# A change to a kernel

A Trainium2 kernel in raw Bass. Each change is traced through the code before it is run; then its result is given, and at the end why.

## The inputs

From the reference program:

~~~python
kernel_name = 'mk_adj_ffn_d1_adj_r2_80bec1'
~~~

The reference program's inputs, by name, type and shape:

~~~text
x: float32 [2048, 512]
adj: float32 [2048, 2048]
L0_gnn_adj_scaling_factor: float32 []
L0_gnn_weight: float32 [512, 512]
L0_gnn_wgt_alpha: float32 []
L0_gnn_act_alpha: float32 []
L0_gnn_act_alpha2: float32 []
L0_ffn_Wr: float32 [512, 16]
L0_ffn_br: float32 [16]
L0_ffn_W1: float32 [16, 512, 512]
L0_ffn_b1: float32 [16, 512]
L0_ffn_g1: float32 [16, 512]
L0_ffn_be1: float32 [16, 512]
L0_ffn_W2: float32 [16, 512, 512]
L0_ffn_b2: float32 [16, 512]
~~~

## The kernel

This version passes the check below. Parts that the changes do not touch are left out, as marked.

~~~python
from contextlib import ExitStack
from itertools import product
import numpy as np
import concourse.bass as bass
from concourse import mybir
ALU = mybir.AluOpType
ACT = mybir.ActivationFunctionType
F32 = mybir.dt.float32
F32R = mybir.dt.float32r
I32 = mybir.dt.int32
AX_X = mybir.AxisListType.X
P = 128
N = 2048
D = 512
E = 16
T = N // P
C = D // P
TOP = 2
SLOTS = (TOP * N - E) // P + E
SLOTS += SLOTS % 2
TAB = SLOTS + 6
# ... lines 22 to 24 left out
TQ = 4
STEPS = T // 2
WINDOWS = 2 * (T - TQ)
ROW = D + E
PAGES = 16
BATCHES = ((0, 4), (4, 4), (8, 3), (11, 3), (14, 2))
# ... lines 31 to 41 left out
    return (routed_after(t) + 3) // 2
PICK_IN = (6, 12, 18)
# ... lines 44 to 53 stand in the diff
BIAS_OUT_IN, WEIGHTS_IN = 6, 10
LN_EPS = 1e-5
MAGIC = 1.5 * 2.0 ** 23
PAGE_MAGIC = P * MAGIC
N_ACT = 15.0
# ... lines 59 to 66 stand in the diff
    _at += _w
CONSTS = _at
FIRST_CONSTS = COLS["neg_half"][1]
X_LOADS = ((0, 2), (2, 2), (4, 4), (8, 4), (12, 4))
AHEAD = 6
def constants():
    k = np.zeros((P, CONSTS), np.float32)
    p = np.arange(P)
    def put(name, v):
        a, b = COLS[name]
        k[:, a:b] = v
# ... lines 78 to 80 left out
    put("minus_row", -p[None, :])
    put("iota_page", P * np.arange(E * PAGES)[None, :])
    put("iota_slot_1", np.arange(TAB)[None, :] + 1)
    put("iota_e", np.tile(np.arange(E), TOP * TQ)[None, :])
    put("token_1", P * np.arange(T)[None, :] + p[:, None] + 1)
    mine = np.stack([p // PAGES, p // PAGES + E // 2], 1)
    before = np.arange(E)[None, None, :] < mine[:, :, None]
# ... lines 88 to 97 stand in the diff
    put("neg_half", -0.5)
    put("minus_one", -1.0)
    return k
class Chain:
    def __init__(self, eng, sem):
        self.eng, self.sem = eng, sem
        self.base, self.n, self.i, self.per = 0, 0, None, 0
    def link(self, ins):
        self.need(self.mark(ins))
# ... lines 107 to 110 left out
    def need(self, at):
        self.eng.wait_ge(self.sem, at if self.i is None else self.i * self.per + at)
    def enter(self, i, per):
        self.base, self.n, self.i, self.per = self.base + self.n, 0, i, per
# ... lines 115 to 117 left out
def gnn_moe_program(nc, x, adj_steps, gnn_w, scalars, wr, br, w1, b1, g1, be1, w2, b2, consts, xn_rows, bias_dram, out):
    with ExitStack() as ctx:
        usable = nc.sbuf_usable_end
        first = (nc.sbuf_base + 31) // 32 * 32
        where = [first]
        def place(name, shape, dt):
            size = int(np.prod(shape[1:])) * 4
            t = nc.alloc_sbuf_tensor_at(name, shape, dt, offset=where[0])
            where[0] += (size + 31) // 32 * 32
            assert where[0] <= usable, (name, where[0], usable)
            return t
        def sem(name):
            return ctx.enter_context(nc.semaphore(name))
        k_sb = place("k_sb", [P, CONSTS], F32)
        sc = place("sc", [P, 4], F32)
        g1_sb = place("g1_sb", [P, E * C], F32)
        be1_sb = place("be1_sb", [P, E * C], F32)
        br_sb = place("br_sb", [P, E], F32)
        wr_sb = place("wr_sb", [P, C * E], F32)
        bias_hi = place("bias_hi", [P, D], F32R)
        bias_lo = place("bias_lo", [P, D], F32R)
        two_rows = place("two_rows", [P, P], F32R)
        w_raw = place("w_raw", [P, 2, 2, C * D], F32)
# ... lines 141 to 143 left out
        x_st = place("x_st", [P, 2, 6], F32)
# ... lines 145 to 153 left out
        so_far = place("so_far", [P, T + 1, E], F32R)
        cand = place("cand", [P, TOP * TQ * E], F32)
        low = place("low", [P, TOP, TQ], F32)
# ... lines 157 to 160 left out
        scratch = place("scratch", [P, T, E], F32)
        tri_r = place("tri_r", [P, P], F32R)
# ... lines 163 to 169 stand in the diff
        words_f = place("words_f", [P, SLOTS // 2], F32)
        sel = place("sel", [P, 2, TAB], F32R)
        dumps = place("dumps", [P, TAB], F32)
        pages_f = place("pages_f", [P, 2, E], F32)
        picks = place("picks", [P, 5, E], F32)
        pl = place("pl", [P, 16], F32)
        used_i = place("used_i", [P, 1], I32)
# ... lines 177 to 188 left out
        end_adj = where[0]
        w_int = place("w_int", [P, C * D], F32R)
        x_sb = place("x_sb", [P, T, D], F32)
        hits_at = where[0]
# ... lines 193 to 211 stand in the diff
        g_sb = place("g_sb", [P, 2, D], F32)
        gt_hi = place("gt_hi", [P, 2, D], F32R)
        gt_lo = place("gt_lo", [P, 2, D], F32R)
        y_sb = place("y_sb", [P, 2, D], F32)
        idx_s = place("idx_s", [P, 3], I32)
# ... lines 217 to 220 left out
        where[0] = hits_at
        hit_sets = [(place("hit_val0", [P, 2 * TQ, E * PAGES], F32R), place("hit_row0", [P, 2 * TQ, P], F32R))]
        assert where[0] <= end_hits
        where[0] = xq_at
        hit_sets.append((place("hit_val1", [P, 2 * TQ, E * PAGES], F32R), place("hit_row1", [P, 2 * TQ, P], F32R)))
        assert where[0] <= end_adj
        ps = ctx.enter_context(nc.psum_tensor("ps", [P, 8, D], F32))
        def const(name):
            a, b = COLS[name]
            return k_sb[:, a:b]
# ... lines 231 to 261 left out
        acc_read = sem("acc_read")
# ... lines 263 to 266 left out
        xn_t_ok = sem("xn_t_ok")
        router_mm = sem("router_mm")
        logits_ok = sem("logits_ok")
        mid_out = [sem(f"mid_out{i}") for i in range(2)]
# ... lines 271 to 277 left out
        gates_out = sem("gates_out")
# ... lines 279 to 286 left out
        table_mm = sem("table_mm")
        tab_ok = sem("tab_ok")
# ... lines 289 to 294 left out
        raw_in = [sem(f"raw{n}_in") for n in (1, 2)]
        split_hi = [sem(f"split{n}_hi") for n in (1, 2)]
        split_lo = [sem(f"split{n}_lo") for n in (1, 2)]
# ... lines 298 to 304 left out
        rows_ok = sem("rows_ok")
# ... lines 306 to 311 left out
        g_hi_ok = sem("g_hi_ok")
        g_lo_ok = sem("g_lo_ok")
# ... lines 314 to 319 stand in the diff
        def side_bank(i):
            return ps[:, 4 + i, :]
        def norm_bank(t):
            return ps[:, 6 + t % 2, :]
# ... lines 324 to 333 stand in the diff
            return ps[:, 2 + par, :]
        def ht_ps(par):
            return ps[:, 4 + par, :]
        def y_ps(par):
            return ps[:, 6 + par, :]
        def load_plan(eng, j):
            return eng.value_load(plan[0:1, bass.ds(j, 1)], min_val=0, max_val=2 ** 24 - 1)
# ... lines 341 to 347 left out
        def _(sp):
            sp.dma_start(sc[:, :], scalars).then_inc(scalars_in, 16)
            sp.dma_start(gw_raw[:, :], gnn_w).then_inc(gw_in, 16)
            sp.dma_start(k_sb[:, 0:FIRST_CONSTS], consts[:, 0:FIRST_CONSTS]).then_inc(consts_in, 16)
            def load_x(i):
                t0, n = X_LOADS[i]
                sp.dma_start(x_sb[:, t0:t0 + n, :].rearrange("p t d -> p (t d)"),
                             x[:, t0 * D:(t0 + n) * D]).then_inc(x_in[i], 16)
            def load_adj(n):
                return sp.dma_start(adj_raw[:, n % 2, :], adj_steps[n * P:(n + 1) * P, :]).then_inc(adj_in[n % 2], 16)
            def give_gates(b):
                t0, n = BATCHES[b]
                sp.wait_ge(dense_ok, b + 1)
# ... lines 361 to 381 left out
            def load_static(n, e):
                sp.wait_ge(raw_in[n], e * 48)
                sp.wait_ge(split_lo[n], e - 1)
                load_layer(n, e, slice(e * P, (e + 1) * P), e % 2, slice(e % 4 * D, (e % 4 + 1) * D))
            def store_biases():
                sp.wait_ge(bias_ok, 1)
                for n in range(2):
                    for h, half in enumerate((bias_hi, bias_lo)):
                        sp.dma_start(bias_dram[n, :, h, :], half[32 * n:32 * n + E, :].bitcast(F32)).then_inc(bias_out, 16)
            def first_weights(i):
                n, e, h = i // 2 % 2, i // 4, i % 2
                if not h:
                    if e:
                        sp.wait_ge(raw_in[n], e * 48)
                    load_bias(n, e, slice(e * D, (e + 1) * D))
                load_half(n, h, slice(e * P, (e + 1) * P), e)
            for n in range(2, STEPS + WINDOWS):
                sp.wait_ge(adj_lo_ok, n - 1)
# ... lines 400 to 403 left out
                if w == WEIGHTS_IN:
                    sp.wait_ge(bias_out, 64)
                    sp.wait_ge(bias_zero, 2)
                if WEIGHTS_IN <= w < WEIGHTS_IN + 8:
# ... lines 408 to 415 stand in the diff
            load_static(0, 2)
            with sp.Fori(1, E // 2 - 1) as j:
                for n, ahead in ((1, 0), (0, 1), (1, 1), (0, 2)):
                    sp.wait_ge(raw_in[n], j * 96 + 48 * ahead)
                    sp.sem_inc(sp_turn, 1)
                    sp.wait_ge(split_lo[n], j * 2 + (ahead - 1))
                    sp.sem_inc(sp_turn, 1)
# ... lines 423 to 427 left out
        def _(pool):
            own = Chain(pool, pool_own)
            pool.dma_start(g1_sb[:, :], g1).then_inc(small_in, 16)
            pool.dma_start(be1_sb[:, :], be1).then_inc(small_in, 16)
            pool.dma_start(br_sb[:, :], br).then_inc(small_in, 16)
            pool.dma_start(wr_sb[:, :], wr).then_inc(small_in, 16)
            neg_half = const("neg_half")
# ... lines 435 to 438 left out
            def x_scale(t):
                pool.wait_ge(x_var, t + 1)
                own.link(pool.tensor_tensor(x_pow[:, t:t + 1], x_pow[:, t:t + 1], neg_half, ALU.pow))
                pool.tensor_scalar(rstd[:, t, :], rstd[:, t, :], x_pow[:, t:t + 1], None, ALU.mult).then_inc(x_rstd, 1)
# ... lines 443 to 466 left out
            def last_rstd(t):
                pool.wait_ge(mid_ok, t + 1)
                own.link(pool.tensor_scalar(rstd[:, t, 1:2], mv[:, t, 1:2], LN_EPS, None, ALU.add))
                pool.tensor_tensor(rstd[:, t, 0:1], rstd[:, t, 1:2], neg_half, ALU.pow).then_inc(mid_rstd, 1)
            def dense_gates(b):
                t0, n = BATCHES[b]
# ... lines 473 to 477 left out
                pool.tensor_tensor(dense[:, tiles, :], dense[:, tiles, :], scratch[:, tiles, :], ALU.add).then_inc(dense_ok, 1)
            def row_hits(b, first, last):
                pool.wait_ge(placed_ok, b + 1)
                if b >= 2 and not first:
                    pool.wait_ge(table_mm, b - 1)
                for j in range(first, last):
                    ins = pool.tensor_scalar(hit_sets[b % 2][1][:, j, :], const("minus_row"),
# ... lines 485 to 501 stand in the diff
                    to[:, s % 2, :], None, xn_rows,
                    bass.IndirectOffsetOnAxis(ap=tok_i[:, s:s + 1], axis=0)).then_inc(landed[s % 2], 16)
            for i in range(2):
                pool.wait_ge(mid_out[i], 16 * T)
            pool.wait_ge(gates_out, 16 * len(BATCHES))
# ... lines 507 to 514 left out
            def slot_rstd(s, par):
                pool.wait_ge(h_var, s + 1)
                pool.tensor_tensor(h_rs[:, par, 0:1], h_rs[:, par, 2:3], neg_half, ALU.pow).then_inc(h_rstd, 1)
            def add_rows(at, par):
                pool.sem_inc(pool_turn, 1)
                pool.indirect_dma_start(
                    out, bass.IndirectOffsetOnAxis(ap=at, axis=0),
                    y_sb[:, par, :], None, compute_op=ALU.add).then_inc(scattered[par], 16)
# ... lines 523 to 525 left out
                pool.wait_ge(y_ok, s + 3)
                add_rows(scat_i[:, s:s + 1], s % 2)
            slot_rstd(0, 0)
# ... lines 529 to 538 stand in the diff
                    slot_rstd(s + 1, (s + 1) % 2)
                    fetch(s)
                    give(s - 1, (word & 1) if s % 2 else (earlier >> 1))
# ... lines 542 to 554 left out
            pool.tensor_copy(idx_s[:, :], scat_i[:, bass.ds(rest * 2 + 1, 3)]).then_inc(idx_ok, 1)
# ... lines 556 to 566 left out
        def _(act):
# ... lines 568 to 572 left out
            def scale_x(t):
# ... lines 574 to 576 left out
                act.activation(xq[:, t % 2, :], x_sb[:, t, :], ACT.Identity, scale=rstd[:, t, 0:1],
                               bias=rstd[:, t, 1:2]).then_inc(x_scaled, 1)
            def scale_w(c):
                act.activation(gw_raw[:, c * D:(c + 1) * D], gw_raw[:, c * D:(c + 1) * D], ACT.Identity,
                               scale=small[:, 20:21], bias=small[:, 21:22]).then_inc(w_scaled, 1)
# ... lines 582 to 589 left out
            def norm_xn(t):
# ... lines 591 to 594 left out
                act.activation(xn[:, t % 2, :], x_sb[:, t, :], ACT.Identity, scale=rstd[:, t, 0:1],
                               bias=rstd[:, t, 1:2]).then_inc(xn_ok, 1)
            def store_xn(t):
                act.dma_start(out[t * P:(t + 1) * P, :], x_sb[:, t, :]).then_inc(mid_out[t % 2], 16)
                act.wait_ge(xn_ok, t + 1)
                act.dma_start(xn_rows[t * P:(t + 1) * P, 0:D], xn[:, t % 2, :]).then_inc(mid_out[t % 2], 16)
            def finish_t(t):
                act.wait_ge(xn_tp, t + 1)
                act.activation(xn_t[:, t % 2, :], norm_bank(t), ACT.Copy).then_inc(xn_t_ok, 1)
# ... lines 604 to 623 left out
            act.wait_ge(tables_in, 16)
            def gate_exp(b):
# ... lines 626 to 631 stand in the diff
                if w == 4:
                    finish_t(2)
# ... lines 634 to 638 left out
                    if copied_in(t) == w and t != 2:
                        finish_t(t)
# ... lines 641 to 646 stand in the diff
            norm_xn(T - 2)
            store_xn(T - 2)
# ... lines 649 to 658 left out
            act.preload_act_table(ACT.Gelu)
            act.wait_ge(table_mm, 4)
# ... lines 661 to 666 stand in the diff
                act.activation(xt_hi[:, par, :], xt_ps(par), ACT.Copy).then_inc(x_hi_ok, 1)
            def gated(n, par, landed):
                act.wait_ge(mm2, n + 1)
                act.wait_ge(scattered[par], landed)
                act.activation(y_sb[:, par, :], y_ps(par), ACT.Copy, scale=gate[:, bass.ds(n + 1, 1)]).then_inc(y_ok, 1)
            def split_next(n, e, start):
                with act.If(start == 1):
                    at = bass.ds(((e + 1) & 1) * (C * D), C * D)
                    act.wait_ge(raw_in[n], e * 48 + 96)
                    act.activation(w_hi[:, n, at], w_raw[:, n, :, :].rearrange("p a n -> p (a n)")[:, at],
                                   ACT.Copy).then_inc(split_hi[n], 1)
            def slot_gate(s, par, e):
                rows = xg_first if isinstance(s, int) and s < 2 else xg
                act.activation(gate[:, s + 1:s + 2] if isinstance(s, int) else gate[:, bass.ds(s + 1, 1)],
                               rows[:, par, bass.ds(e + D, 1)], ACT.Copy).then_inc(gate_ok, 1)
            for i in range(2):
                act.wait_ge(mid_out[i], 16 * T)
# ... lines 684 to 687 left out
            rest = act.value_load(pairs[0:1, 0:1], min_val=E // 2 - 2, max_val=SLOTS // 2 - 2)
            slot_x_hi(1, 1)
# ... lines 690 to 695 stand in the diff
                act.wait_ge(h_tp, s + 1)
                for c in range(C):
                    ins = act.activation(g_sb[:, par, c * P:(c + 1) * P], ht_ps(par)[:, c * P:(c + 1) * P],
                                         ACT.Gelu, scale=g1_sb[:, bass.ds(e_s * C + c, 1)],
                                         bias=be1_sb[:, bass.ds(e_s * C + c, 1)])
                ins.then_inc(gelu_ok, 1)
                act.wait_ge(gelu_ok, s + 1)
                act.activation(gt_hi[:, par, :], g_sb[:, par, :], ACT.Copy).then_inc(g_hi_ok, 1)
# ... lines 704 to 730 left out
        def _(dve):
            own = Chain(dve, dve_own)
# ... lines 733 to 767 left out
            def round_w(c):
                at = slice(c * D, (c + 1) * D)
# ... lines 770 to 834 left out
                dve.tensor_copy(two_rows[:, :], const("two_rows").to_broadcast([P, P])).then_inc(rows_ok, 1)
# ... lines 836 to 843 left out
            def pick(b):
                t0, n = BATCHES[b]
# ... lines 846 to 859 left out
            def choose(b):
                t0, n = BATCHES[b]
# ... lines 862 to 874 left out
            def gate_values(b):
                t0, n = BATCHES[b]
# ... lines 877 to 881 left out
            def find(b):
                t0, n = BATCHES[b]
                flat, cd, lw = batch_cand(b)
                at = where_f[:, b % 2]
# ... lines 886 to 894 left out
                dve.scalar_tensor_tensor(at[:, 0, :, 0:n], placed[:, 1, :, 0:n], PAGE_MAGIC, placed[:, 0, :, 0:n],
                                         ALU.subtract, ALU.subtract).then_inc(placed_ok, 1)
            def val_hits(b, first, last):
                t0, n = BATCHES[b]
                if not first:
                    dve.wait_ge(placed_ok, b + 1)
                    if b >= 2:
                        dve.wait_ge(table_mm, b - 1)
                for j in range(first, last):
                    i, k = j // 2, j % 2
                    ins = dve.tensor_scalar(hit_sets[b % 2][0][:, j, :], const("iota_page"), where_f[:, b % 2, 1, k, i:i + 1],
                                            const("token_1")[:, t0 + i:t0 + i + 1], ALU.is_equal, ALU.mult)
                if last == 2 * n:
                    ins.then_inc(hits_ok, 1)
# ... lines 909 to 913 left out
            def norm_last(t):
                dve.wait_ge(mid_rstd, t + 1)
                dve.wait_ge(xn_tp, t - 1)
                dve.wait_ge(mid_out[t % 2], 32 * (t // 2))
                dve.tensor_scalar(xn[:, t % 2, :], x_sb[:, t, :], mv[:, t, 0:1], rstd[:, t, 0:1], ALU.subtract, ALU.mult
                                  ).then_inc(xn_ok, 1)
            def split_piece(n, par, piece, ready):
                at = slice(par * C * D + piece * D, par * C * D + (piece + 1) * D)
                dve.wait_ge(split_hi[n], ready)
                ins = dve.tensor_tensor(w_lo[:, n, at], w_raw[:, n, par, piece * D:(piece + 1) * D],
# ... lines 924 to 929 stand in the diff
            for w in range(WINDOWS):
                first, *others = [t for t in range(T) if added_in(t) == w] or [None]
# ... lines 932 to 943 left out
                for b in range(3):
                    if w == PICK_IN[b]:
                        pick(b)
                    if w == CHOOSE_IN[b]:
                        choose(b)
# ... lines 949 to 957 stand in the diff
            add_tile(T - 1)
# ... lines 959 to 991 stand in the diff
            def field(kind, i):
                at = kind * TAB + i
                return fields[:, at:at + SLOTS].rearrange("p (n two) -> p n two", two=2)[:, :, 0]
            dve.scalar_tensor_tensor(begins[:, :], field(2, 1), 2.0, field(2, 0), ALU.mult, ALU.add)
            link(dve.scalar_tensor_tensor(words_f[:, :], field(1, 4), 2.0 ** FIELD, field(0, 3), ALU.mult, ALU.add))
# ... lines 997 to 1002 stand in the diff
                dve.tensor_tensor(xt_lo[:, par, :], xt_ps(par), xt_hi[:, par, :].bitcast(F32), ALU.subtract).then_inc(x_lo_ok, 1)
            def slot_stats(s, par):
                dve.wait_ge(mm1, s + 1)
                link(dve.bn_stats(h_stats[:, par, :], h_ps(par)))
                dve.sem_inc(dve_turn, 1)
                link(dve.bn_aggr(h_mv[:, par, :], h_stats[:, par, :]))
                dve.tensor_scalar(h_rs[:, par, 2:3], h_mv[:, par, 1:2], LN_EPS, None, ALU.add).then_inc(h_var, 1)
            def split_next(n, e, start):
                with dve.If(start == 1):
                    dve.wait_ge(split_hi[n], e + 2)
                    for h in range(2):
                        at = bass.ds(((e + 1) & 1) * (C * D) + h * (C * D // 2), C * D // 2)
# ... lines 1015 to 1021 left out
            def slot_g_lo(s, par):
                dve.wait_ge(g_hi_ok, s + 1)
                dve.tensor_tensor(gt_lo[:, par, :], g_sb[:, par, :], gt_hi[:, par, :].bitcast(F32),
                                  ALU.subtract).then_inc(g_lo_ok, 1)
# ... lines 1026 to 1067 left out
        def _(pe):
            ident = const("ident")
            ones = const("ones")
# ... lines 1071 to 1130 left out
            def finish_t(t):
                pe.wait_ge(xn_ok, t + 1)
                if t >= 2:
                    pe.wait_ge(xn_t_ok, t - 1)
# ... lines 1135 to 1138 left out
            def router(t):
                pe.wait_ge(xn_t_ok, t + 1)
                if t >= 2:
                    pe.wait_ge(logits_ok, t - 1)
# ... lines 1143 to 1146 left out
            tri = const("tri")
            def rank(b):
                t0, n = BATCHES[b]
                at = rank_ps[:, 0:n * E]
                first = first_r[:, :].unsqueeze(1).to_broadcast([P, n, E])
                pe.wait_ge(picked, b + 1)
                pe.wait_ge(placed_ok, b)
# ... lines 1154 to 1175 stand in the diff
                for j in range(2 * n):
                    for h in range(2):
# ... lines 1178 to 1183 stand in the diff
            for hs in range(2 * WINDOWS):
                half_step(hs)
                for t in range(T - 2):
                    if routed_after(t) == hs:
                        router(t)
                for t in range(T - 2):
                    if transposed_after(t) == hs:
                        finish_t(t)
                for b in range(3):
                    if RANKS_AFTER[b] == hs:
                        rank(b)
# ... lines 1195 to 1205 stand in the diff
            pe.wait_ge(tab_rows_ok, 1)
            pe.wait_ge(acc_read, T)
            pe.wait_ge(xn_t_ok, T)
            last_table()
            pe.wait_ge(tab_ok, 1)
            pe.wait_ge(sel_ok, 1)
# ... lines 1212 to 1217 stand in the diff
                    ins = pe.matmul(words_ps[:, kind * TAB:(kind + 1) * TAB], word_r[:, col:col + 1].to_broadcast([P, P]),
                                    sel[:, h, :], start=h == 0, stop=h == 1)
            ins.then_inc(words_mm, 1)
            def rows_t(s, par, landed):
                rows, rows_in = (xg_first, first_in) if isinstance(s, int) and s < 2 else (xg, gathered)
                pe.wait_ge(rows_in[par], landed)
                for c in range(C):
                    ins = pe.transpose(xt_ps(par)[:, c * P:(c + 1) * P], rows[:, par, c * P:(c + 1) * P], ident)
                ins.then_inc(x_tp, 1)
            def layer(dst, n, s, par, e, act_hi, act_lo, lo_ok, done):
                at = [bass.ds((e & 1) * (C * D) + c * D, D) for c in range(C)]
# ... lines 1229 to 1233 left out
                for c in range(C):
                    pe.matmul(dst, act_lo[:, par, c * P:(c + 1) * P], w_hi[:, n, at[c]], start=False, stop=False)
                pe.wait_ge(split_lo[n], e + 1)
                for c in range(C):
                    ins = pe.matmul(dst, act_hi[:, par, c * P:(c + 1) * P], w_lo[:, n, at[c]], start=False, stop=c == C - 1)
                ins.then_inc(done, 1)
            def layer_1(s, par, e):
# ... lines 1241 to 1246 stand in the diff
            def hidden_t(s, par):
                pe.wait_ge(h_hat_ok, s + 1)
                for c in range(C):
                    ins = pe.transpose(ht_ps(par)[:, c * P:(c + 1) * P], h_hat[:, par, c * P:(c + 1) * P], ident)
                ins.then_inc(h_tp, 1)
            def slot(s, par, e_before, e_ahead, landed):
                hidden_t(s, par)
                if e_before is not None:
# ... lines 1255 to 1261 stand in the diff
            layer_1(0, 0, 0)
            pe.wait_ge(table_ok, 1)
# ... lines 1264 to 1289 left out
def kernel(x, adj, L0_gnn_adj_scaling_factor, L0_gnn_weight, L0_gnn_wgt_alpha, L0_gnn_act_alpha, L0_gnn_act_alpha2,
# ... lines 1291 to 1307 left out
    ins = {
        "x": np.ascontiguousarray(np.asarray(x).reshape(T, P, D).transpose(1, 0, 2).reshape(P, T * D)),
        "adj_steps": adj_by_step(np.asarray(adj)),
        "gnn_w": chunked(L0_gnn_weight),
        "scalars": rows(scalars),
        "wr": chunked(L0_ffn_Wr),
# ... lines 1314 to 1325 left out
    xn_rows = nc.dram_tensor("xn_rows", [N, ROW], F32, kind="Internal").ap()
    bias_dram = nc.dram_tensor("bias_dram", [2, E, 2, D], F32, kind="Internal").ap()
    out = nc.dram_tensor("out", [_OUT_ROWS, D], F32, kind="ExternalOutput").ap()
    gnn_moe_program(nc, xn_rows=xn_rows, bias_dram=bias_dram, out=out, **aps)
    r = run_bass_kernel_spmd(nc, [{f"in_{n}": a for n, a in ins.items()}], core_ids=[0])
    return r.results[0]["out"][:N]
~~~

## The check

Each version is built for the chip and then run in the instruction-level simulator with its race detector on. The run must end, and the outputs must be finite and agree with the reference within bounds. A version can fail by a data race, a semaphore race, a deadlock, NaN or inf, wrong values, a read of memory that it has not written, or a refusal by the build. The simulator fills memory that was never written with NaN and refuses most reads of bytes that still belong to an earlier tile.

## Change 1, to the kernel above

~~~diff
--- before.py
+++ after.py
@@ -44,10 +44,15 @@
 CHOOSE_IN = (8, 14, 20)
 FIND_IN = (10, 16, 22)
 RANKS_AFTER = (16, 28, 40)
-TABLE_AFTER = (30, 42)
+TABLE_AFTER = (30, 39)
+EARLY_ROWS_AFTER = 45
+EARLY_TILES = 8
+EARLY_HI_IN = {13: 0, 17: 1}
+EARLY_LO_IN = {13: (0, 0), 14: (0, 1), 15: (0, 2), 17: (0, 3), 20: (1, 0), 21: (1, 1), 23: (1, 2)}
+EARLY_PAD_IN, EARLY_TOKENS_IN = 16, 21
 HITS_IN = {10: (0, 2), 11: (0, 3), 12: (0, 4), 13: (0, 5), 14: (0, 7), 15: (0, 8),
-           16: (1, 2), 17: (1, 3), 18: (1, 4), 19: (1, 5), 20: (1, 7), 21: (1, 8), 22: (2, 2), 23: (2, 3)}
-ROWS_BEHIND = {8: (0, 0, 4), 9: (0, 4, 8), 11: (1, 0, 4), 12: (1, 4, 8), 14: (2, 0, 6)}
+           16: (1, 3), 17: (1, 5), 18: (1, 6), 19: (1, 8), 22: (2, 2), 23: (2, 4)}
+ROWS_BEHIND = {8: (0, 0, 4), 9: (0, 4, 8), 10: (1, 0, 4), 11: (1, 4, 8), 14: (2, 0, 6)}
 DENSE_BEHIND = {8: 0, 11: 1, 14: 2}
 FIELD = 5
 NO_WORD = sum((E - 1) << FIELD * i for i in range(5))
@@ -59,8 +64,8 @@
 N_WGT = 7.0
 _WIDTHS = [("ident", P), ("ones", P), ("neg_half", 1), ("tri", P), ("minus_row", P), ("iota_page", E * PAGES), ("iota_slot_1", TAB),
            ("iota_e", TOP * TQ * E), ("token_1", T), ("two_rows", 1), ("dump_row_1", 1), ("plan_mask", 5 * E),
-           ("page", 1), ("page_1", 1), ("word_of", 2 * 3), ("first_rank", E),
-           ("minus_one", 1)]
+           ("page", 1), ("least", E), ("word_of", 2 * 3), ("first_rank", E),
+           ("minus_one", 1), ("first_row", 1)]
 COLS, _at = {}, 0
 for _name, _w in _WIDTHS:
     COLS[_name] = (_at, _at + _w)
@@ -88,10 +93,11 @@
     own = np.arange(E)[None, None, :] == mine[:, :, None]
     put("plan_mask", np.concatenate([before, own, np.ones((P, 1, E))], 1).reshape(P, 5 * E) / P)
     put("page", (p % PAGES)[:, None])
-    put("page_1", (p % PAGES + 1)[:, None])
-    starts = (p % PAGES == 0)[:, None] * (mine < E - 1)
-    put("word_of", np.concatenate([mine - (E - 1) + E * starts, mine - (E - 1),
-                                   (p % PAGES == 0)[:, None] * np.ones((1, 2))], 1))
+    put("least", P * np.where(np.arange(E) == 0, 2, 1)[None, :])
+    put("first_row", (p == 0)[:, None])
+    begin = (p % PAGES)[:, None] == np.where(mine == 0, 1, 0)
+    starts = begin * (mine < E - 1)
+    put("word_of", np.concatenate([mine - (E - 1) + E * starts, mine - (E - 1), begin], 1))
     put("first_rank", (p == 0)[:, None] * P * PAGES * np.arange(E)[None, :])
     put("two_rows", (p < 2)[:, None])
     put("dump_row_1", (N + p + 1)[:, None])
@@ -163,7 +169,7 @@
         ones_r = place("ones_r", [P, P], F32R)
         ident_r = place("ident_r", [P, P], F32R)
         first_r = place("first_r", [P, E], F32R)
-        tab_rows = place("tab_rows", [P, E * PAGES], F32R)
+        tab_rows = place("tab_rows", [P, 2 * E * PAGES], F32R)
         tab_sb = place("tab_sb", [P, 2, P], F32)
         word_r = place("word_r", [P, 2 * 3], F32R)
         fields = place("fields", [P, 3 * TAB], F32)
@@ -193,19 +199,31 @@
         gw_raw = place("gw_raw", [P, C * D], F32)
         relu_sb = place("relu_sb", [P, 2, D], F32)
         end_hits = where[0]
+        xg_at = where[0]
         xn = place("xn", [P, 2, D], F32)
         xn_t = place("xn_t", [P, 2, D], F32)
         b_raw = place("b_raw", [P, D], F32)
         end_gnn = where[0]
         bias_row = [place(f"bias_row{n}", [P, 4 * D], F32R) for n in (1, 2)]
+        e_xg = place("e_xg", [P, ROW], F32)
+        e_h_hat = e_xg[:, 0:D]
+        e_y = e_xg[:, 0:D]
+        e_gate = place("e_gate", [P, 1], F32)
+        e_small = place("e_small", [P, 16], F32)
+        e_tok = place("e_tok", [P, 2], I32)
+        where[0] = hits_at
+        e_g = place("e_g", [P, D], F32)
+        where[0] = end_adj
+        e_w = place("e_w", [P, 2, 2, C * D], F32R)
+        where[0] = xg_at
+        xg = place("xg", [P, 2, ROW], F32)
+        xg_first = place("xg_first", [P, 2, ROW], F32)
+        assert where[0] <= end_gnn
         where[0] = end_fixed
         w_hi = place("w_hi", [P, 2, 2 * C * D], F32R)
         w_lo = place("w_lo", [P, 2, 2 * C * D], F32R)
         end_w = where[0]
         where[0] = max(end_w, end_adj)
-        ffn0 = where[0]
-        xg = place("xg", [P, 2, ROW], F32)
-        xg_first = place("xg_first", [P, 2, ROW], F32)
         xt_hi = place("xt_hi", [P, 2, D], F32R)
         xt_lo = place("xt_lo", [P, 2, D], F32R)
         h_hat = place("h_hat", [P, 2, D], F32)
@@ -314,6 +332,24 @@
         mm2 = sem("mm2")
         y_ok = sem("y_ok")
         scattered = [sem(f"scattered{i}") for i in range(2)]
+        e_split_hi = [sem(f"e_split{n}_hi") for n in (1, 2)]
+        e_split_lo = [sem(f"e_split{n}_lo") for n in (1, 2)]
+        e_tok_ok = sem("e_tok_ok")
+        e_in = sem("e_in")
+        e_x_tp = sem("e_x_tp")
+        e_x_hi_ok = sem("e_x_hi_ok")
+        e_x_lo_ok = sem("e_x_lo_ok")
+        e_mm1 = sem("e_mm1")
+        e_var = sem("e_var")
+        e_rstd = sem("e_rstd")
+        e_h_hat_ok = sem("e_h_hat_ok")
+        e_h_tp = sem("e_h_tp")
+        e_gelu_ok = sem("e_gelu_ok")
+        e_g_hi_ok = sem("e_g_hi_ok")
+        e_g_lo_ok = sem("e_g_lo_ok")
+        e_mm2 = sem("e_mm2")
+        e_y_ok = sem("e_y_ok")
+        e_scattered = sem("e_scattered")
         block = ctx.enter_context(nc.Block())
         def acc_bank(t):
             return ps[:, t if t < TQ else 4 + t % 2, :]
@@ -324,10 +360,13 @@
         def router_ps(t):
             return ps[:, t % 2, 0:E]
         rank_ps = ps[:, 3, :]
-        table_ps = ps[:, 2, 0:E * PAGES]
+        table_ps = ps[:, 2, :]
         table_t_ps = ps[:, 4:7:2, 0:P]
-        compact_ps = ps[:, 5, 0:TAB]
-        words_ps = ps[:, 7, 0:3 * TAB]
+        compact_ps = ps[:, 7, 0:TAB]
+        e_x_ps, e_h_ps, e_h_t_ps, e_y_ps = ps[:, 6, :], ps[:, 5, :], ps[:, 0, :], ps[:, 6, :]
+        e_x_hi, e_x_lo = bias_hi, bias_lo
+        e_g_hi, e_g_lo = bias_hi, bias_lo
+        words_ps = ps[:, 5, 0:3 * TAB]
         def xt_ps(par):
             return ps[:, par, :]
         def h_ps(par):
@@ -408,8 +447,9 @@
                     first_weights(w - WEIGHTS_IN)
                 if w == 14:
                     give_gates(0)
-                if w == 20:
+                if w == 19:
                     give_gates(1)
+            sp.wait_ge(gates_out, 32)
             for b in range(2, 5):
                 give_gates(b)
             sp.wait_ge(x_tp, 2)
@@ -485,17 +525,37 @@
                                              where_f[:, b % 2, 0, j % 2, j // 2:j // 2 + 1], None, ALU.is_equal)
                 if last == (2 if b == 4 else 2 * BATCHES[b][1]):
                     ins.then_inc(rows_hit, 1)
+            def early_gather():
+                for i in range(2):
+                    pool.wait_ge(mid_out[i], 16 * EARLY_TILES)
+                pool.wait_ge(gates_out, 32)
+                pool.wait_ge(e_tok_ok, 1)
+                pool.indirect_dma_start(e_xg[:, :], None, xn_rows[0:EARLY_TILES * P, :],
+                                        bass.IndirectOffsetOnAxis(ap=e_tok[:, 0:1], axis=0)).then_inc(e_in, 16)
+            def early_rstd():
+                pool.wait_ge(e_var, 1)
+                own.link(pool.tensor_tensor(e_small[:, 9:10], e_small[:, 8:9], neg_half, ALU.pow))
+                pool.tensor_scalar(e_small[:, 10:11], e_small[:, 6:7], e_small[:, 9:10], -1.0, ALU.mult, ALU.mult
+                                   ).then_inc(e_rstd, 1)
+            def early_scatter():
+                pool.wait_ge(e_y_ok, 1)
+                pool.indirect_dma_start(
+                    out, bass.IndirectOffsetOnAxis(ap=e_tok[:, 1:2], axis=0),
+                    e_y, None, compute_op=ALU.add).then_inc(e_scattered, 16)
             for t in range(T - 1):
                 tile_rstd(t)
                 if t in DENSE_BEHIND:
                     dense_gates(DENSE_BEHIND[t])
                 if t in ROWS_BEHIND:
                     row_hits(*ROWS_BEHIND[t])
+                if t == T - 3:
+                    early_gather()
             last_rstd(T - 1)
             row_hits(3, 0, 6)
             dense_gates(3)
             dense_gates(4)
             row_hits(4, 0, 2)
+            early_rstd()
             def gather(s):
                 to, landed = (xg_first, first_in) if s < 2 else (xg, gathered)
                 return pool.indirect_dma_start(
@@ -529,10 +589,12 @@
             pool.wait_ge(gate_ok, 3)
             gather(4)
             slot_rstd(1, 1)
+            early_scatter()
             fetch(0)
             slot_rstd(2, 0)
             fetch(1)
             give(0, 1)
+            pool.wait_ge(e_scattered, 16)
             def pool_pair(j):
                 earlier, word = load_begins(pool, j - 1), load_begins(pool, j)
                 for s in (2 * j, 2 * j + 1):
@@ -626,6 +688,30 @@
                 t0, n = BATCHES[b]
                 act.wait_ge(gate_d, b + 1)
                 act.activation(gates[:, 1, t0:t0 + n], gates[:, 0, t0:t0 + n], ACT.Exp).then_inc(exp_ok, 1)
+            def early_hi(n):
+                act.wait_ge(raw_in[n], 48)
+                for i in range(2):
+                    act.wait_ge(mid_out[i], (0, 128)[n])
+                act.activation(e_w[:, n, 0, :], w_raw[:, n, 0, :], ACT.Copy).then_inc(e_split_hi[n], 1)
+            def early_x_hi():
+                act.wait_ge(e_x_tp, 1)
+                act.activation(e_x_hi[:, :], e_x_ps, ACT.Copy).then_inc(e_x_hi_ok, 1)
+                act.activation(e_gate[:, :], e_xg[:, D:D + 1], ACT.Copy)
+            def early_h_hat():
+                act.wait_ge(e_rstd, 1)
+                act.activation(e_h_hat, e_h_ps, ACT.Identity, scale=e_small[:, 9:10], bias=e_small[:, 10:11]
+                               ).then_inc(e_h_hat_ok, 1)
+            def early_gelu():
+                act.wait_ge(e_h_tp, 1)
+                for c in range(C):
+                    ins = act.activation(e_g[:, c * P:(c + 1) * P], e_h_t_ps[:, c * P:(c + 1) * P], ACT.Gelu,
+                                         scale=g1_sb[:, c:c + 1], bias=be1_sb[:, c:c + 1])
+                ins.then_inc(e_gelu_ok, 1)
+                act.wait_ge(e_gelu_ok, 1)
+                act.activation(e_g_hi[:, :], e_g[:, :], ACT.Copy).then_inc(e_g_hi_ok, 1)
+            def early_gated():
+                act.wait_ge(e_mm2, 1)
+                act.activation(e_y, e_y_ps, ACT.Copy, scale=e_gate[:, 0:1]).then_inc(e_y_ok, 1)
             for w in range(WINDOWS):
                 n = STEPS + w
                 hi_step(n % 2, 16 * (n // 2 + 1), n - 1)
@@ -641,6 +727,9 @@
                 for b in range(3):
                     if w == CHOOSE_IN[b] + 1:
                         gate_exp(b)
+                if w in EARLY_HI_IN:
+                    early_hi(EARLY_HI_IN[w])
+            early_x_hi()
             def split(n, par, arrived):
                 act.wait_ge(raw_in[n], arrived)
                 act.activation(w_hi[:, n, par * C * D:(par + 1) * C * D], w_raw[:, n, par, :], ACT.Copy).then_inc(split_hi[n], 1)
@@ -661,6 +750,8 @@
             act.activation(tab_rows[:, :], table_ps, ACT.Copy).then_inc(tab_rows_ok, 1)
             act.wait_ge(table_mm, len(BATCHES))
             act.activation(tab_sb[:, :, :], table_t_ps, ACT.Copy).then_inc(tab_ok, 1)
+            early_h_hat()
+            early_gelu()
             split(1, 0, 48)
             def slot_x_hi(s, par):
                 act.wait_ge(x_tp, s + 1)
@@ -690,6 +781,7 @@
             slot_gate(1, 1, expert_in(word, 1))
             slot_x_hi(2, 0)
             slot_gate(2, 0, expert_in(word, 2))
+            early_gated()
             split_next(0, expert_in(word, 1), starts_in(word, 1))
             def slot(s, par, word, landed, last=False):
                 e_s, e_a = expert_in(word, par), expert_in(word, par + 2)
@@ -924,6 +1016,36 @@
                                         w_hi[:, n, at].bitcast(F32), ALU.subtract)
                 if piece == C - 1:
                     ins.then_inc(split_lo[n], 1)
+            def early_pad():
+                link(dve.tensor_scalar(e_small[:, 0:1], rank_ps[:, P:P + 1], -1.0, float(P), ALU.mult, ALU.add))
+                link(dve.tensor_scalar(e_small[:, 1:2], e_small[:, 0:1], 0.0, const("first_row"), ALU.max, ALU.mult))
+                link(dve.tensor_tensor(so_far[:, EARLY_TILES, 0:1], so_far[:, EARLY_TILES, 0:1].bitcast(F32), e_small[:, 1:2],
+                                       ALU.add))
+            def early_tokens():
+                dve.wait_ge(table_mm, 2)
+                link(dve.tensor_scalar(e_small[:, 2:3], table_ps[:, 0:1], 0.0, const("dump_row_1"), ALU.is_equal, ALU.mult))
+                dve.tensor_scalar(e_tok[:, 0:1], table_ps[:, 0:1], -1.0, 0.0, ALU.add, ALU.max)
+                dve.scalar_tensor_tensor(e_tok[:, 1:2], table_ps[:, 0:1], -1.0, e_small[:, 2:3], ALU.add, ALU.add
+                                         ).then_inc(e_tok_ok, 1)
+            def early_lo(n, c):
+                at = slice(c * D, (c + 1) * D)
+                dve.wait_ge(e_split_hi[n], 1)
+                t = c + 8 * n
+                dve.wait_ge(mid_out[t % 2], 32 * (t // 2 + 1))
+                ins = dve.tensor_tensor(e_w[:, n, 1, at], w_raw[:, n, 0, at], e_w[:, n, 0, at].bitcast(F32), ALU.subtract)
+                if c == C - 1:
+                    ins.then_inc(e_split_lo[n], 1)
+            def early_x_lo():
+                dve.wait_ge(e_x_hi_ok, 1)
+                dve.tensor_tensor(e_x_lo[:, :], e_x_ps, e_x_hi[:, :].bitcast(F32), ALU.subtract).then_inc(e_x_lo_ok, 1)
+            def early_stats():
+                dve.wait_ge(e_mm1, 1)
+                link(dve.bn_stats(x_st[:, 0, :], e_h_ps))
+                link(dve.bn_aggr(e_small[:, 6:8], x_st[:, 0, :]))
+                dve.tensor_scalar(e_small[:, 8:9], e_small[:, 7:8], LN_EPS, None, ALU.add).then_inc(e_var, 1)
+            def early_g_lo():
+                dve.wait_ge(e_g_hi_ok, 1)
+                dve.tensor_tensor(e_g_lo[:, :], e_g[:, :], e_g_hi[:, :].bitcast(F32), ALU.subtract).then_inc(e_g_lo_ok, 1)
             dve.memset(top[:, :, :], 0.0)
             dve.wait_ge(tables_in, 16)
             link(dve.tensor_scalar(so_far[:, 0, :], const("first_rank"), 0.0, None, ALU.mult))
@@ -949,9 +1071,16 @@
                     if w == FIND_IN[b]:
                         find(b)
                         gate_values(b)
+                if w == EARLY_PAD_IN:
+                    early_pad()
+                if w == EARLY_TOKENS_IN:
+                    early_tokens()
+                if w in EARLY_LO_IN:
+                    early_lo(*EARLY_LO_IN[w])
                 if w in HITS_IN:
                     b, last = HITS_IN[w]
                     val_hits(b, HITS_IN[w - 1][1] if w - 1 in HITS_IN and HITS_IN[w - 1][0] == b else 0, last)
+            early_x_lo()
             add_br(T - 3)
             pick(3)
             choose(3)
@@ -959,33 +1088,36 @@
             find(3)
             norm_last(T - 1)
             add_br(T - 2)
-            val_hits(2, 3, 6)
+            val_hits(2, 4, 6)
             val_hits(3, 0, 6)
             add_br(T - 1)
             pick(4)
             choose(4)
             gate_values(3)
             gate_values(4)
+            early_stats()
             find(4)
             val_hits(4, 0, 4)
             last_rows()
             link(dve.tensor_scalar(pages_f[:, 0, :], rank_ps[:, P:P + E], P // 2 - 0.5, PAGE_MAGIC, ALU.add, ALU.add))
-            link(dve.tensor_scalar(pages_f[:, 1, :], pages_f[:, 0, :], PAGE_MAGIC, float(P), ALU.subtract, ALU.max))
+            link(dve.scalar_tensor_tensor(pages_f[:, 1, :], pages_f[:, 0, :], PAGE_MAGIC, const("least"),
+                                          ALU.subtract, ALU.max))
             link(dve.tensor_tensor(picks[:, :, :], const("plan_mask").rearrange("p (a e) -> p a e", e=E),
                                    pages_f[:, 1, :].unsqueeze(1).to_broadcast([P, 5, E]), ALU.mult))
             link(dve.tensor_reduce(pl[:, 0:5], picks[:, :, :], AX_X, ALU.add))
             link(dve.tensor_scalar(pl[:, 6:8], pl[:, 2:4], const("page"), None, ALU.is_gt))
-            link(dve.scalar_tensor_tensor(pl[:, 8:10], pl[:, 0:2], const("page_1"), pl[:, 6:8], ALU.add, ALU.mult))
+            link(dve.scalar_tensor_tensor(pl[:, 8:10], pl[:, 0:2], const("page"), pl[:, 6:8], ALU.add, ALU.mult))
             for h in range(2):
                 ins = dve.tensor_scalar(sel[:, h, :], const("iota_slot_1"), pl[:, 8 + h:9 + h], None, ALU.is_equal)
             ins.then_inc(sel_ok, 1)
+            early_lo(1, 3)
             for piece in range(C):
                 split_piece(0, 0, piece, 1)
             dve.wait_ge(compact_mm, 1)
             dve.tensor_scalar(tok_i[:, :], compact_ps, -1.0, 0.0, ALU.add, ALU.max).then_inc(tok_ok, 1)
             link(dve.tensor_scalar(dumps[:, :], compact_ps, 0.0, const("dump_row_1"), ALU.is_equal, ALU.mult))
             dve.scalar_tensor_tensor(scat_i[:, :], compact_ps, -1.0, dumps[:, :], ALU.add, ALU.add)
-            link(dve.tensor_scalar(used_i[:, :], pl[:, 4:5], 3.0, None, ALU.subtract))
+            link(dve.tensor_scalar(used_i[:, :], pl[:, 4:5], 4.0, None, ALU.subtract))
             dve.tensor_scalar(pairs[:, :], used_i[:, :], 1, None, ALU.arith_shift_right)
             dve.wait_ge(words_mm, 1)
             link(dve.tensor_scalar(fields[:, :], words_ps, 0.0, None, ALU.add))
@@ -997,6 +1129,7 @@
             for i in (2, 1, 0):
                 link(dve.scalar_tensor_tensor(words_f[:, :], words_f[:, :], 2.0 ** FIELD, field(0, i), ALU.mult, ALU.add))
             dve.tensor_scalar(plan[:, :], words_f[:, :], float(NO_WORD), None, ALU.add).then_inc(table_ok, 1)
+            early_g_lo()
             split(0, 1, 2)
             def slot_x_lo(s, par):
                 dve.wait_ge(x_hi_ok, s + 1)
@@ -1154,22 +1287,25 @@
                 pe.matmul(at.rearrange("p (t e) -> p t e", e=E), ones_r[:, :], first, start=True, stop=False)
                 pe.matmul(at, tri_r[:, :], chosen[:, t0:t0 + n, :].rearrange("p t e -> p (t e)"), start=False, stop=False)
                 ins = pe.matmul(at, ones_r[:, :], so_far[:, t0:t0 + n, :].rearrange("p t e -> p (t e)"), start=False, stop=True)
-                if t0 + n == T:
-                    ins = pe.matmul(rank_ps[:, P:P + E], ones_r[:, :], so_far[:, T, :], start=True, stop=True)
+                if t0 + n in (EARLY_TILES, T):
+                    ins = pe.matmul(rank_ps[:, P:P + E], ones_r[:, :], so_far[:, t0 + n, :], start=True, stop=True)
                 ins.then_inc(ranks, 1)
             def table(b):
                 val, row = hit_sets[b % 2]
                 pe.wait_ge(hits_ok, b + 1)
                 pe.wait_ge(rows_hit, b + 1)
+                at = table_ps[:, b // 2 * (E * PAGES):(b // 2 + 1) * (E * PAGES)]
                 for j in range(2 * BATCHES[b][1]):
-                    ins = pe.matmul(table_ps, row[:, j, :], val[:, j, :], start=b == 0 and j == 0,
-                                    stop=b == 3 and j == 2 * BATCHES[3][1] - 1)
+                    ins = pe.matmul(at, row[:, j, :], val[:, j, :], start=b % 2 == 0 and j == 0,
+                                    stop=b % 2 == 1 and j == 2 * BATCHES[b][1] - 1)
                 ins.then_inc(table_mm, 1)
             def last_table():
                 val, row = hit_sets[0]
                 n = BATCHES[4][1]
                 for h in range(2):
-                    pe.matmul(table_t_ps[:, h, :], tab_rows[:, h * P:(h + 1) * P], ident_r[:, :], start=True, stop=False)
+                    for g in range(2):
+                        at = (2 * g + h) * P
+                        pe.matmul(table_t_ps[:, h, :], tab_rows[:, at:at + P], ident_r[:, :], start=g == 0, stop=False)
                 pe.wait_ge(hits_ok, 5)
                 pe.wait_ge(rows_hit, 5)
                 pe.wait_ge(last_rows_hit, 1)
@@ -1178,6 +1314,46 @@
                         ins = pe.matmul(table_t_ps[:, h, :], val[:, j, h * P:(h + 1) * P], row[:, j, :],
                                         start=False, stop=j == 2 * n - 1)
                 ins.then_inc(table_mm, 1)
+            def early_rows():
+                pe.wait_ge(e_in, 16)
+                pe.wait_ge(xn_t_ok, T - 3)
+                for c in range(C):
+                    ins = pe.transpose(e_x_ps[:, c * P:(c + 1) * P], e_xg[:, c * P:(c + 1) * P], ident)
+                ins.then_inc(e_x_tp, 1)
+            def early_part(dst, act_part, n, low, last=False):
+                for c in range(C):
+                    ins = pe.matmul(dst, act_part[:, c * P:(c + 1) * P], e_w[:, n, low, c * D:(c + 1) * D],
+                                    start=False, stop=last and c == C - 1)
+                return ins
+            def early_layer_1():
+                pe.wait_ge(rows_ok, 1)
+                pe.wait_ge(e_split_hi[0], 1)
+                pe.wait_ge(e_x_hi_ok, 1)
+                pe.wait_ge(acc_read, T)
+                pe.matmul(e_h_ps, two_rows[:, :], bias_row[0][:, 0:D], start=True, stop=False)
+                early_part(e_h_ps, e_x_hi, 0, 0)
+            def early_layer_1_lo():
+                pe.wait_ge(e_split_lo[0], 1)
+                early_part(e_h_ps, e_x_hi, 0, 1)
+            def early_layer_1_end():
+                pe.wait_ge(e_x_lo_ok, 1)
+                early_part(e_h_ps, e_x_lo, 0, 0, last=True).then_inc(e_mm1, 1)
+            def early_hidden():
+                pe.wait_ge(e_h_hat_ok, 1)
+                pe.wait_ge(logits_ok, T - 1)
+                for c in range(C):
+                    ins = pe.transpose(e_h_t_ps[:, c * P:(c + 1) * P], e_h_hat[:, c * P:(c + 1) * P], ident)
+                ins.then_inc(e_h_tp, 1)
+            def early_layer_2():
+                pe.wait_ge(e_split_hi[1], 1)
+                pe.wait_ge(e_g_hi_ok, 1)
+                pe.wait_ge(tab_ok, 1)
+                pe.matmul(e_y_ps, two_rows[:, :], bias_row[1][:, 0:D], start=True, stop=False)
+                early_part(e_y_ps, e_g_hi, 1, 0)
+                pe.wait_ge(e_split_lo[1], 1)
+                early_part(e_y_ps, e_g_hi, 1, 1)
+                pe.wait_ge(e_g_lo_ok, 1)
+                early_part(e_y_ps, e_g_lo, 1, 0, last=True).then_inc(e_mm2, 1)
             pe.wait_ge(tables_in, 16)
             pe.wait_ge(rounded, 1)
             pe.wait_ge(small_in, 64)
@@ -1195,11 +1371,17 @@
                 for b in range(2):
                     if TABLE_AFTER[b] == hs:
                         table(b)
+                if hs == EARLY_ROWS_AFTER:
+                    early_rows()
+            pe.wait_ge(e_x_lo_ok, 1)
             finish_t(T - 2)
             rank(3)
             router(T - 2)
+            early_layer_1()
             finish_t(T - 1)
+            early_layer_1_lo()
             router(T - 1)
+            early_layer_1_end()
             table(2)
             table(3)
             rank(4)
@@ -1212,6 +1394,7 @@
             for h in range(2):
                 ins = pe.matmul(compact_ps, tab_sb[:, h, :], sel[:, h, :].bitcast(F32), start=h == 0, stop=h == 1)
             ins.then_inc(compact_mm, 1)
+            pe.wait_ge(e_h_hat_ok, 1)
             for kind in range(3):
                 for h in range(2):
                     col = 2 * kind + h
@@ -1241,6 +1424,8 @@
                 pe.wait_ge(x_hi_ok, s + 1)
                 layer(h_ps(par), 0, s, par, e, xt_hi, xt_lo, x_lo_ok, mm1)
             def layer_2(s, par, e):
+                if isinstance(s, int) and s == 0:
+                    pe.wait_ge(e_y_ok, 1)
                 pe.wait_ge(g_hi_ok, s + 1)
                 pe.wait_ge(y_ok, s + 1)
                 layer(y_ps(par), 1, s, par, e, gt_hi, gt_lo, g_lo_ok, mm2)
@@ -1255,7 +1440,8 @@
                     layer_2(s - 1, 1 - par, e_before)
                 rows_t(s + 3, 1 - par, landed)
                 layer_1(s + 2, par, e_ahead)
-            pe.wait_ge(rows_ok, 1)
+            early_hidden()
+            early_layer_2()
             pe.wait_ge(tok_ok, 1)
             rows_t(0, 0, 16)
             rows_t(1, 1, 16)
~~~

### Trace

1. Hunks in order.
- Schedule constants: table(1) moves to hs 39; early tables are added; batch 1 hits finish in w 19 and batch 2 starts in w 22.
- Constants: `page_1` goes; `least`, `first_row` and a new `word_of` appear.
- SBUF: `tab_rows` doubles. `e_xg`, `e_gate`, `e_small`, `e_tok` are placed after `bias_row`; `e_g` at `hits_at`; `e_w` at `end_adj`; `xg`, `xg_first` move over `xn`, `xn_t`, `b_raw`.
- 18 names of semaphores; banks: table 2 whole, compact 7, words 5, early x 6, h 5, h_t 0, y 6.
- SP: `give_gates(1)` at w 19, plus a wait for `gates_out` 32.
- Pool: early gather, rstd, scatter, wait for `e_scattered`.
- ACT, DVE, PE: the early slot's split, layers, LN, gelu, gating; table in two halves; plan shifted by one slot.

2. SBUF overlays. `xg` and `xg_first` are 2*528*4 = 4224 B each, 8448 B together; `xn`, `xn_t`, `b_raw` give 4096+4096+2048 = 10240 B. The assert holds. Gathers wait for all of `mid_out` and for tokens, and tokens come from `compact_mm`, issued on PE after the last transposes and router matmuls. The Trainium skill states that MATMULs complete in program order on TensorE, so those reads are over. New resident bytes are about 2.3 KiB for the early buffers, 1 KiB for `tab_rows` and 64 B of constants. The total cannot be formed because other placements are left out.

3. `e_w` is 4 blocks of 8 KiB: [0,0] over `w_int`, [0,1] over `x_sb` tiles 0-3, [1,0] over tiles 4-7, [1,1] over tiles 8-11. Is any tile still live? `early_hi(1)` waits `mid_out[i]` 128: four tiles per parity, 32 each, so tiles 0-7 are stored. `early_lo(n, c)` uses t = c+8n and 32*(t//2+1): t=0 gives 32, t=3 gives 64, t=8 gives 160, t=11 gives 192. Each is the count after that tile, and it also covers the ACT read that made `xn`. Can later tiles fill the count early? `norm_last` waits the previous tile of its parity; the matching wait of `norm_xn` is left out. `w_int` users are also left out, but `round_w` serves the GNN's first product, before window 13.

4. What later overwrites `e_w`? If `end_adj` is the larger, `xt_hi`, `xt_lo` lie on [0,0], `h_hat`, `g_sb` on [0,1], `gt_hi`, `gt_lo` on [1,0], `y_sb` on [1,1]. All are written downstream of `rows_t(0,...)`, which PE issues after `early_layer_2`. That closes it. Whether `w_lo` could reach past `end_adj` is not printed.

5. `bias_hi`, `bias_lo` become the early operands. SP waits `bias_out` 64 before the first weights; `early_hi` waits `raw_in` 48, which follows. The DRAM stores are therefore done. `w_raw[:, n, 0]` is next loaded behind a wait for `split_lo[n]`, past the early splits on DVE.

6. Pad. `rank(1)` now ends with `rank_ps[:, P:P+E]` from `so_far[:, 8]`. `find(1)` at w 16 precedes `early_pad` in the same window, so `ranks` has been seen. `so_far[:, 0]` is first_rank times 0.0, so column 0 is a pure count. With count 120, row 0 gains 8 and later ranks start at 128; with 140 it gains 0. `pick(2)` is at w 18, after it, and `rank(2)` needs `picked` 3, so neither PE nor DVE meets the write.

7. Table halves. b=0,1 write columns 0:256, b=2,3 write 256:512. The start at b=2 clears the written-bits of the bank, not its data, as the Trainium skill says; b=0,1 are complete, so nothing is lost. `early_tokens` waits `table_mm` 2, and table(2) comes after `early_rows`, which waits `e_in`, hence `e_tok_ok`.

8. Plan. The old slot index plus one was before+page+1; one page leaves the list, so before+page. Expert 0 page 0 gives 0, which no `iota_slot_1` entry equals. `least` gives expert 0 two pages, so slot 0 is its page 1 and `begin` is set there. Slots used drop by one: 3.0 becomes 4.0. Consistent.

9. PSUM reuse.
- Bank 6: `xn_t_ok` 13 frees tile 12; tile 14 waits `e_x_lo_ok`; early y waits `tab_ok`; `layer_2(0)` waits `e_y_ok`.
- Bank 5: `acc_read` T before early h; words wait `e_h_hat_ok`.
- Bank 0: `logits_ok` 15 covers tile 14; `rows_t(0)` comes after `e_g_hi_ok`.
- Bank 7: compact waits `xn_t_ok` T.
All are closed by waits on the reader.

10. Deadlock? PE at hs 45 waits `e_in`; Pool issues it after tile 13 and `e_tok_ok` (DVE w 21), which needs table(1) at hs 39, hits at w 19, `rows_hit` 2 behind tile 11. SP gives gates 1 after `dense_ok` 2, also behind tile 11. No backward edge shows. After the loop: `early_x_hi` needs only `e_x_tp`; DVE `early_x_lo` precedes `pick(3)`; `add_tile(T-1)` precedes `find(3)`, and rank(3) precedes `early_layer_1`. `early_stats` needs `e_mm1`, before table(2) on PE; `find(4)` follows. ACT `early_h_hat` needs Pool's `early_rstd`, after `row_hits(4, 0, 2)`. `early_g_lo` follows `table_ok`, whose `words_mm` precedes `early_layer_2` on PE. `early_gated` follows `slot_gate(2...)`, and Pool's scatter follows `gate_ok` 3. No cycle. The exact windows of `transposed_after` are left out.

11. Same-engine reads on ACT: `e_gate` is written in `early_x_hi` and read as scale in `early_gated`; a wait on ACT's own later `e_gelu_ok` lies between, on a strict FIFO engine. `e_g` has the same wait.

12. DRAM. The gather takes `xn_rows[0:EARLY_TILES * P, :]`, after those tiles' stores and `gates_out` 32; SP holds the third batch until 32, so the count is exact. The scatter follows all `mid_out`. Is slot 0's scatter ordered behind it? `give(0, 1)` precedes `pool.wait_ge(e_scattered, 16)`, and nothing else waits on `e_scattered`. The Trainium skill warns that an accumulate beside another access of the same bytes loses writes. Slot 0 is expert 0's second page, so its token rows are disjoint. Padding rows go to N+p in both: they meet only if the early page has fewer than 128 tokens and slot 0 is short too. That depends on the routing, and these rows lie outside `[:N]`. The plan already lets scatters of one expert run beside each other, so disjoint rows are its design.

13. Correction to step 12: values returned cannot change through dump rows; only a race report could follow, and only for such counts.

14. Weighing: no certain fault is found. The riskiest accesses are the early scatter beside slot 0's, a possible race only on shared dump rows, and `e_w` over `x_sb`, closed by `dve.wait_ge(mid_out[t % 2], 32 * (t // 2 + 1))` and, for tiles 4-7, by `early_hi(1)`'s waits for `mid_out[i]` 128. Space and unseen schedules are smaller doubts. The forecast is a pass, with a data race as the likeliest alternative.

Verdict before the run: it passes the check (chance of passing: 69 in 100).

### Result

The version failed with a data race.

~~~text
RaceCondition: Single-core race (core 0)
READ(out) without proper synchronization with prior op WRITE(out) that updates e_scattered to 16, but this READ only waited on e_scattered >= 0. Both are SDMA packets (numbered per (queue, engine) ring, over the whole run, in the order their producers registered them): prior is packet #14 on SWDGE queue 0 (qPoolDynamic) engine 15; current is packet #17 on SWDGE queue 0 (qPoolDynamic) engine 15: same ring (engine 15), but no packet from #14 up to (not including) #17 carries DMB, and a bit on the later packet itself orders nothing before it. Remedy: DMB on the earlier packet (or one between them [cut]
Prior Instruction I-685 :  PL DMACopy out=[dt.float32@out_set:[[512, 2176], [1, 512]]] in=[dt.float32@e_xg_114_set:[[528, 128], [1, 512]], dt.int32@e_tok_117_set+1:[[2, 128], [1, 1]], R[Pool_last_index_683]] queue=qPoolDynamic mode=Copy oob_is_err=True cce_op=AluOpType.add single_packet=False ant_dge_precooked=False  update:S[e_scattered]+=16
Current Instruction I-702 :  PL DMACopy out=[dt.float32@out_set:[[512, 2176], [1, 512]]] in=[dt.float32@y_sb_130_set:[[1024, 128], [1, 512]], dt.int32@scat_i_67_set:[[54, 128], [1, 1]], R[Pool_last_index_700]] queue=qPoolDynamic mode=Copy oob_is_err=True cce_op=AluOpType.add single_packet=False ant_dge_precooked=False  update:S[scattered0]+=16
~~~

## Trying a fix

Step 12 found it: the prior I-685, packet #14, is `early_scatter`, and the current I-702, packet #17, is the slot-0 scatter from `give(0, 1)`. Its accumulate read of `out` had waited for `e_scattered` >= 0, because the wait for 16 stands one line too late.

~~~diff
--- before.py
+++ after.py
@@ -594,6 +594,6 @@
             slot_rstd(2, 0)
             fetch(1)
+            pool.wait_ge(e_scattered, 16)
             give(0, 1)
-            pool.wait_ge(e_scattered, 16)
             def pool_pair(j):
                 earlier, word = load_begins(pool, j - 1), load_begins(pool, j)
~~~

Pool now sees all 16 increments of the early scatter before it issues slot 0's, and every later scatter follows in Pool's order. The wait adds no deadlock, since `early_scatter` is already issued and its DMA needs nothing from later Pool work. No space or count changes. What remains is a second fault that this race hid: the `e_w` overlay, the shifted plan, or left-out schedule lines. These looked closed in the trace, so a pass is likely. Chance of passing: 85 in 100.

The patched version passed the check.

The pass confirms that `pool.wait_ge(e_scattered, 16)` ahead of `give(0, 1)` removes the reported race, and that no second fault was hidden behind it in this check; the patched version was not run on a chip. It cures the fault with real order. It gives up only the overlap of the early scatter with `give(0, 1)` and slot 0's scatter: the Pool work after that call stood behind the same wait before the patch too.

## Why change 1 failed

An accumulate reads its destination and writes it later, so the Trainium skill's DMA page asks for the earlier DMA's full completion count first. Sharing a ring does not order a read after an earlier write. Before the change no early scatter existed, so `give(0, 1)` was the first accumulate into `out`.

The message gives whole-`out` patterns, not rows. The overlap is likely the dump rows: expert 0's page 0 and slot 0, its page 1, may both be short, and an empty place p goes to row `N + p` in both.

On a chip an addition to a shared row may be lost. If the two pages' token rows are disjoint, as the ranks imply, only dump rows suffer, and `r.results[0]["out"][:N]` drops them. Returned values would then survive; not run.

The trace in hindsight. Step 12 met the exact pair and let it go: "The plan already lets scatters of one expert run beside each other, so disjoint rows are its design." That was assumed; the body of `give` is not fully printed. More to the point, the old design differs: pages of one expert fill in rank order, so only its last can be short. `early_pad` ends that, and step 6's own count of 120 leaves eight dump rows in page 0.

Nor need this be rare. Eight tiles hold 1024 tokens, two picks each over 16 experts: 128 on average, exactly one page, so a short page 0 is ordinary if the routing is near even. Page 1 then takes picks of the later eight tiles, again 128 on average, so it can easily be short too.

Step 13 then weighed returned values, "only a race report could follow", although a data race is itself a failure under the check. Step 14 named the right pair among the riskiest, yet forecast a pass. Apart from the fault, step 2's "about 2.3 KiB" is slightly high: 2112, 32, 64 and 32 B make 2240 B, about 2.2 KiB, which changes nothing.

To carry over. When a change adds an accumulating scatter beside existing ones, check that its completion wait stands before any later access that may touch the same rows, and recheck padding rows: a page newly allowed to be short can share them with the next.
